# A change to a kernel

A Trainium2 kernel in Tile for eight cores. Each change is traced through the code before it is run; then its result is given, and at the end why.

## The inputs

From the reference program:

~~~python
kernel_name = 'mk_macaron_d1_jaxref_r8_9f22a4'
_drawn_inputs = setup_float32
def setup_float32(seed: int=0):
    np.random.seed(seed)
    _w = jnp.asarray
    def _L0_attn_setup():
        import jax, jax.numpy as jnp
        import numpy as np
        N_HEAD = 32
        ROPE_BASE = 10000.0
        def _rope_cos_sin(T, n_elem, dtype):
            theta = 1.0 / ROPE_BASE ** (jnp.arange(0, n_elem, 2, dtype=dtype) / n_elem)
            seq_idx = jnp.arange(T, dtype=dtype)
            idx_theta = jnp.outer(seq_idx, theta)
            idx_theta2 = jnp.concatenate([idx_theta, idx_theta], axis=-1)
            return (jnp.cos(idx_theta2), jnp.sin(idx_theta2))
        def _apply_rope(x, cos, sin):
            d2 = x.shape[-1] // 2
            rot = jnp.concatenate([-x[..., d2:], x[..., :d2]], axis=-1)
            return x * cos + rot * sin
        key = jax.random.key(0)
        k1, k2, k3, k4 = jax.random.split(key, 4)
        B, T, C = (1, 256, 512)
        s_in = 1.0 / np.sqrt(C)
        return {'x': jax.random.normal(k1, (B, T, C), jnp.float32), 'w_attn': jax.random.normal(k2, (3 * C, C), jnp.float32) * s_in, 'w_proj': jax.random.normal(k3, (C, C), jnp.float32) * s_in, 'adapter_wte': jax.random.normal(k4, (10, C), jnp.float32), 'gating': jnp.ones((1,), jnp.float32)}
    _L0_attn_in = _L0_attn_setup()
    def _L0_ffn_setup():
        import jax, jax.numpy as jnp
        import numpy as np
        HIDDEN = 512
        INTER = 1376
        def _ternary_quantize(w):
            scale = jnp.mean(jnp.abs(w))
            return jnp.clip(jnp.round(w / scale), -1.0, 1.0) * scale
        key = jax.random.key(0)
        kx, kg, ku, kd = jax.random.split(key, 4)
        x = jax.random.normal(kx, (2, 256, HIDDEN), dtype=jnp.float32)
        w_gate = _ternary_quantize(jax.random.normal(kg, (INTER, HIDDEN), dtype=jnp.float32) * 0.02)
        w_up = _ternary_quantize(jax.random.normal(ku, (INTER, HIDDEN), dtype=jnp.float32) * 0.02)
        w_down = _ternary_quantize(jax.random.normal(kd, (HIDDEN, INTER), dtype=jnp.float32) * 0.02)
        return {'x': x, 'w_gate': w_gate, 'w_up': w_up, 'w_down': w_down}
    _L0_ffn_in = _L0_ffn_setup()
    _d = {'L0_attn_x': _L0_attn_in['x'], 'L0_attn_w_attn': _L0_attn_in['w_attn'], 'L0_attn_w_proj': _L0_attn_in['w_proj'], 'L0_attn_adapter_wte': _L0_attn_in['adapter_wte'], 'L0_attn_gating': _L0_attn_in['gating'], 'L0_ffn_w_gate': _L0_ffn_in['w_gate'], 'L0_ffn_w_up': _L0_ffn_in['w_up'], 'L0_ffn_w_down': _L0_ffn_in['w_down']}
    _x0 = _d['L0_attn_x']
    _d['L0_attn_x'] = jax.random.normal(jax.random.fold_in(jax.random.key(0), 1), (4, 512, 512), dtype=_x0.dtype)
    del _x0
    return _d
def setup_float32(seed=0):
    import zlib
    import numpy as np
    out = dict(_drawn_inputs(seed))
    spreads = {}
    factors = {}
    for name, (base, spread) in spreads.items():
        noise = np.random.default_rng([zlib.crc32(name.encode()), seed]).standard_normal(out[name].shape)
        drawn = base * np.exp(spread * noise) if base else spread * noise
        out[name] = jnp.asarray(drawn.astype(out[name].dtype))
    for name, factor in factors.items():
        out[name] = (out[name] * factor).astype(out[name].dtype)
    return out
def setup_inputs():
    return {k: jnp.asarray(v).astype(jnp.bfloat16) for k, v in setup_float32(0).items()}
~~~

## The kernel

This version passes the check below. Lines that stand in the diff are not repeated here, as marked.

~~~python
import numpy as np
import ml_dtypes
import concourse.bass as bass
import concourse.tile as tile
from concourse import mybir
from concourse.libnrt import (
    PhysicalAddress,
    get_dma_mask_from_physical,
    logical_to_physical_core_id,
)
BF = mybir.dt.bfloat16
F32 = mybir.dt.float32
I8 = mybir.dt.int8
ALU = mybir.AluOpType
AF = mybir.ActivationFunctionType
AX = mybir.AxisListType
HF = 0.5 - 2.0**-17
I_TILES = [i * 128 for i in range(8)] + [992, 1120, 1248]
def input_shard_spec():
    return {"L0_attn_x": (("core_a", "core_b"), None, None)}
def _consts():
    ident = np.eye(128)
    r = np.arange(128)
    hr, jr = r // 32, r % 32
    rsum = (hr[:, None] == hr[None, :]) & (jr[:, None] % 16 == jr[None, :] % 16)
    dup = (hr[:, None] == hr[None, :]) & (jr[:, None] == jr[None, :] % 16)
    mav = (r[:, None] // 16) == (r[None, :] // 16)
    tri = r[None, :] >= r[:, None]
    sel = np.zeros((128, 128))
    for a in range(10):
        sel[a, a::16] = 1
    mak = np.zeros((128, 4, 16))
    for h in range(4):
        mak[32 * h : 32 * h + 32, h, 0:10] = 1
    ones = np.zeros((128, 2, 32))
    ones[:, 0, 0:16] = 1
    ones[:, 1, 16:32] = 1
    theta = 1.0 / 10000.0 ** (np.arange(0, 16, 2, dtype=np.float32) / np.float32(16))
    ang = np.outer(np.arange(512, dtype=np.float32), theta.astype(np.float32)).astype(np.float32)
    ang = np.concatenate([ang, ang], -1)
    cos, sin = np.cos(ang).T, np.sin(ang).T
    sgn = np.where(np.arange(16) < 8, -1.0, 1.0)[:, None]
    cs = np.tile(np.concatenate([cos, sin * sgn], 0), (4, 1))
    parts = [ident, rsum, dup, mav, tri, sel, mak.reshape(128, 64), ones.reshape(128, 64), cs]
    names = ["ident", "rsum", "dup", "mav", "tri", "sel", "mak", "ones", "cs"]
    offs, o = {}, 0
    for n, p in zip(names, parts):
        offs[n] = (o, o + p.shape[1])
        o += p.shape[1]
    return np.concatenate([p.astype(np.float32) for p in parts], 1).astype(ml_dtypes.bfloat16), offs
def kernel(tc, ins, outs):
    nc = tc.nc
    x, w_attn, w_proj = ins["L0_attn_x"], ins["L0_attn_w_attn"], ins["L0_attn_w_proj"]
    adapter, gating = ins["L0_attn_adapter_wte"], ins["L0_attn_gating"]
    w_gate, w_up, w_down = ins["L0_ffn_w_gate"], ins["L0_ffn_w_up"], ins["L0_ffn_w_down"]
    out = outs[0]
    cdata, coff = _consts()
    cdram = nc.inline_tensor(cdata, name="cdata")
    from contextlib import ExitStack
# ... lines 60 to 66 stand in the diff
        def T(shape, dt=BF, name=None):
            return P.tile(shape, dt, name=name)
        xn_in = [T([128, 2, 4, 128], name=f"xn_in{p}") for p in range(2)]
        y_in = [T([128, 2, 2, 128], name=f"y_in{p}") for p in range(2)]
        every = [T([128, 8, 512], name=f"every{p}") for p in range(2)]
        consts = T([128, cdata.shape[1]], name="consts")
        cid = coff["rsum"][0]
        def C(n, rows=128):
# ... lines 75 to 90 stand in the diff
        def load_gu(i0, i1):
            for w, t in ((w_gate, wgT), (w_up, wuT)):
                nc.sync.dma_start_transpose(out=t[:, :, i0:i1], in_=w[i0:i1, :])
        def load_d(a, n):
            i0 = I_TILES[a]
            nc.sync.dma_start_transpose(out=wdT[:, a : a + n, :], in_=w_down[:, i0 : i0 + n * 128])
        load_gu(0, 256)
        load_gu(256, 768)
        load_d(0, 4)
        load_gu(768, 1376)
# ... lines 101 to 131 stand in the diff
            rs = W.tile([128, 1], F32, name="rs")
            xn = W.tile([128, 512], BF, name="xn")
            nc.vector.bn_stats(out=st[:], in_=src)
# ... lines 135 to 149 stand in the diff
                    for k in range(4):
                        nc.tensor.matmul(
                            ps[:, a, w, :],
                            lhsT=wt[:, k, i0 : i0 + 128],
                            rhs=xnT(k),
                            start=k == 0,
# ... lines 156 to 201 stand in the diff
                        rhs=wdT[:, it, :],
# ... lines 203 to 220 stand in the diff
                shared_outs=[t[:] for t in (*xn_in, *y_in, *every)],
                sems=6,
            )
        )
        def me(arm):
            lg = arm.logical
            base = lg - lg % 8
            phys = lambda r: logical_to_physical_core_id(base + r, arm.node_id_4, trn_type="TRN2")
            return lg % 8, phys
        def masks(ps, pds):
            taken, res = 0, []
            per = 16 // len(pds)
            for pd in pds:
                free = get_dma_mask_from_physical(ps, pd) & ~taken
                mine = [e for e in range(16) if free >> e & 1][:per]
                assert len(mine) == per, (ps, pd, free)
                m = sum(1 << e for e in mine)
                taken |= m
                res.append(m)
            return res
        def transfer(src, dst, pd, mask, sem):
            pa = PhysicalAddress.from_phys(pd)
            return bass.RemoteDMATransfer(
                dma_engine_mask=mask,
                srcs=[src],
                dsts=[bass.Dst(dst, rid=pa.rid, pnc=pa.pnc, write_sem=sem)],
            )
        def pair_send(parts, sem, acquire):
            for arm in tc.SwitchCoreId([mybir.EngineType.Pool], n=128):
                rank, phys = me(arm)
                h = rank % 2
                ps = phys(rank)
                members = [rank - h, rank - h + 1]
                ms = masks(ps, [phys(m) for m in members])
                trs = []
                for dh, (m, mask) in enumerate(zip(members, ms)):
                    src, dst = parts(h, dh)
                    trs.append(transfer(src, dst, phys(m), mask, sem.sem))
# ... lines 259 to 357 stand in the diff
                for g in range(4):
                    nc.tensor.matmul(
                        ps[:, b, 4 * g : 4 * g + 4, :],
                        lhsT=qp[:, g, (2 * p + b) * 128 : (2 * p + b + 1) * 128],
                        rhs=akb[:, g],
                        start=True,
                        stop=True,
                    )
            s = ps[:].rearrange("p b h a -> p (b h) a")[:, :, 0:10]
            mx = W.tile([128, 32], F32, name="amx")
            e = W.tile([128, 32, 10], F32, name="aexp")
            nc.vector.tensor_reduce(out=mx[:], in_=s, axis=AX.X, op=ALU.max)
# ... lines 370 to 511 stand in the diff
                rank, phys = me(arm)
                if rank != 0:
                    ps, pd = phys(rank), phys(0)
                    cc.remote_dma_fused(
                        [transfer(fin[:, p, :], every[p][:, rank], pd, get_dma_mask_from_physical(ps, pd), cc.sems[4 + p].sem)]
                    )
                else:
                    n_eng = sum(bin(get_dma_mask_from_physical(phys(r), phys(0))).count("1") for r in range(1, 8))
                    cc.wait_inc(cc.sems[4 + p], n_eng, acquire=[every[p][:]])
            nc.sync.dma_start(out=out[0, 256 * p : 256 * p + 128, :], in_=fin[:, p, :])
# ... lines 522 to 540 stand in the diff
~~~

## The check

Each version is built for the chip and then run in the instruction-level simulator with its race detector on. The run must end, and the outputs must be finite and agree with the reference within bounds. A version can fail by a data race, a semaphore race, a deadlock, NaN or inf, wrong values, a read of memory that it has not written, or a refusal by the build. The simulator fills memory that was never written with NaN and refuses most reads of bytes that still belong to an earlier tile. Tile gives a tile its slot at its first write; tiles of one tag take their slots in the order in which the code first writes them, while other ready work may be reordered; a deadlock over slots is found when the kernel is built. The race detector takes semaphore waits and drains, with what follows from them, as order. Queue order serves between TensorE's matmuls and transposes, except in the row-tile case below; on another engine it does not order a compute instruction's write after an earlier compute instruction's read, whatever the distance. It also counts as data races, when nothing orders them, two engines on one PSUM bank and 32-partition quadrant, reads included; two matmuls from different row tiles of one tiling mode into one bank and quadrant; and two Pool instructions in which different Q7 cores both read or both write the same 16 partitions, the cores being counted from each operand's start partition. A wait on an engine's compute instruction covers its earlier compute instructions. Most reads of SBUF or PSUM bytes last written under another tensor's name are refused, padding included.

## Change 1, to the kernel above

~~~diff
--- before.py
+++ after.py
@@ -60,7 +60,18 @@
     with ExitStack() as es:
         P = es.enter_context(tc.sbuf_pool(name="persist", bufs=1))
         W = es.enter_context(tc.sbuf_pool(name="work", bufs=2))
-        W3 = es.enter_context(tc.sbuf_pool(name="work3", bufs=3))
+        PR = es.enter_context(tc.sbuf_pool(name="probs", bufs=12))
+        es.enter_context(
+            tc.manual_schedule(
+                engines={
+                    mybir.EngineType.PE,
+                    mybir.EngineType.Activation,
+                    mybir.EngineType.DVE,
+                    mybir.EngineType.Pool,
+                    mybir.EngineType.SP,
+                }
+            )
+        )
         pT = es.enter_context(tc.psum_pool(name="pT", bufs=2))
         pS = es.enter_context(tc.psum_pool(name="pS", bufs=2))
         pC = es.enter_context(tc.psum_pool(name="pC", bufs=2))
@@ -75,16 +86,19 @@
             a, b = coff[n]
             return consts[0:rows, a:b]
         ident = C("ident")
+        wrm = T([128, 512], name="wrm")
+        nc.vector.memset(wrm[:], 0.0)
+        neghalf = T([128, 1], F32, name="neghalf")
+        nc.vector.memset(neghalf[:], -0.5)
+        nhf = T([128, 1], F32, name="nhf")
+        nc.vector.memset(nhf[:], -HF)
+        dummy = T([1, 1], F32, name="dummy")
         ha = nc.scalar.partition_id() % 2
         xt = T([128, 2, 512], name="xt")
         for p in range(2):
             nc.scalar.dma_start(out=xt[:, p, :], in_=x[0, bass.ds(ha * 128 + p * 256, 128), :])
         nc.scalar.dma_start(out=consts[:, 0:cid], in_=cdram[:, 0:cid])
-        nc.scalar.dma_start(out=consts[:, cid:], in_=cdram[:, cid:])
-        ad = T([10, 512], name="ad")
-        nc.scalar.dma_start(out=ad[:], in_=adapter[:, :])
-        gt = T([128, 1], name="gt")
-        nc.scalar.dma_start(out=gt[:], in_=gating.rearrange("(a b) -> a b", a=1).broadcast_to([128, 1]))
+        nc.scalar.activation(out=dummy[:], in_=neghalf[0:1, :], func=AF.Silu)
         wgT = T([128, 4, 1376], name="wgT")
         wuT = T([128, 4, 1376], name="wuT")
         wdT = T([128, 11, 512], name="wdT")
@@ -101,31 +115,19 @@
         load_d(4, 4)
         load_d(8, 3)
         hs = nc.sync.partition_id() % 2
-        waT = T([128, 3, 4, 256], name="waT")
-        for w in range(3):
-            nc.sync.dma_start_transpose(
-                out=waT[:, w, :, :], in_=w_attn[bass.ds(hs * 256 + w * 512, 256), :]
-            )
-        wpT = T([128, 4, 512], name="wpT")
-        last_tr = nc.sync.dma_start_transpose(out=wpT[:], in_=w_proj[:, :])
-        nc.gpsimd.memset(wdT[0:32, 8, :], 0.0)
-        neghalf = T([128, 1], F32, name="neghalf")
-        nc.vector.memset(neghalf[:], -0.5)
-        dummy = T([1, 1], F32, name="dummy")
-        nc.scalar.activation(out=dummy[:], in_=neghalf[0:1, :], func=AF.Silu)
-        cnt = [0]
-        def evac(o, i, eng=None, scale=None):
-            cnt[0] += 1
-            e = eng or ("v" if cnt[0] % 3 else "s")
-            if e == "v":
-                if scale is None:
-                    nc.vector.tensor_copy(out=o, in_=i)
-                else:
-                    nc.vector.tensor_scalar(o, i, scale, None, op0=ALU.mult)
-            elif scale is None:
-                nc.scalar.copy(out=o, in_=i)
-            else:
-                nc.scalar.mul(out=o, in_=i, mul=scale)
+        wa = T([128, 3, 2, 512], name="wa")
+        for w in (1, 2, 0):
+            nc.sync.dma_start(
+                out=wa[:, w],
+                in_=w_attn[bass.ds(hs * 256 + w * 512, 256), :].rearrange("(b p) c -> p b c", p=128),
+            )
+        wp = T([128, 4, 512], name="wp")
+        nc.sync.dma_start(out=wp[:], in_=w_proj.rearrange("(b p) c -> p b c", p=128))
+        nc.sync.dma_start(out=consts[:, cid:], in_=cdram[:, cid:])
+        ad = T([10, 512], name="ad")
+        nc.sync.dma_start(out=ad[:], in_=adapter[:, :])
+        gt = T([128, 1], name="gt")
+        nc.sync.dma_start(out=gt[:], in_=gating.rearrange("(a b) -> a b", a=1).broadcast_to([128, 1]))
         def layernorm_T(src, dst):
             st = W.tile([128, 6], F32, name="st")
             mv = W.tile([128, 2], F32, name="mv")
@@ -135,15 +137,21 @@
             nc.vector.bn_aggr(out=mv[:], in_=st[:])
             nc.vector.tensor_scalar(rs[:], mv[:, 1:2], 1e-5, None, op0=ALU.add)
             nc.gpsimd.tensor_tensor(out=rs[:], in0=rs[:], in1=neghalf[:], op=ALU.pow)
-            nc.vector.tensor_scalar(
-                xn[:], src, mv[:, 0:1], rs[:], op0=ALU.subtract, op1=ALU.mult
-            )
+            yield
+            nc.vector.tensor_scalar(xn[:], src, mv[:, 0:1], rs[:], op0=ALU.subtract, op1=ALU.mult)
             ps = pT.tile([128, 4, 128], BF, name="ptx", tag="pT")
             for k in range(4):
                 nc.tensor.transpose(ps[:, k, :], xn[:, k * 128 : k * 128 + 128], ident)
-            evac(dst, ps[:], "v")
-        def ffn_mm(pool, tag, its, xnT, nt):
-            ps = pool.tile([128, len(its), 2, nt], F32, name="gu", tag=tag)
+            yield
+            nc.vector.tensor_copy(out=dst, in_=ps[:])
+        def run(*gens):
+            gens = list(gens)
+            while gens:
+                for g in list(gens):
+                    if next(g, StopIteration) is StopIteration:
+                        gens.remove(g)
+        def ffn_mm(its, xnT, nt):
+            ps = pS.tile([128, len(its), 2, nt], F32, name="gu", tag="pS")
             for a, it in enumerate(its):
                 i0 = I_TILES[it]
                 for w, wt in enumerate((wgT, wuT)):
@@ -156,46 +164,49 @@
                             stop=k == 3,
                         )
             return ps
-        def ffn_act(ps, its, nt, iq, tanh, pool_clip):
+        def ffn_act(ps, its, nt):
             q = len(its)
             shp = [128, q, nt]
             nm = f"{q * nt}"
             s = W.tile(shp, F32, name="silu", tag="silu" + nm)
             v = W.tile(shp, F32, name="vv", tag="vv" + nm)
-            g, u = ps[:, :, 0, :], ps[:, :, 1, :]
-            if tanh:
-                nc.scalar.activation(out=s[:], in_=g, func=AF.Tanh, scale=1.0 / 256)
-                nc.vector.scalar_tensor_tensor(out=s[:], in0=s[:], scalar=1.0, in1=g, op0=ALU.add, op1=ALU.mult)
-                nc.vector.scalar_tensor_tensor(
-                    out=v[:], in0=s[:], scalar=0.5 / 128, in1=u, op0=ALU.mult, op1=ALU.mult
-                )
-            else:
-                nc.scalar.activation(out=s[:], in_=g, func=AF.Silu, scale=1.0 / 128)
-                nc.vector.tensor_tensor(out=v[:], in0=s[:], in1=u, op=ALU.mult)
             c = W.tile(shp, F32, name="clip", tag="clip" + nm)
             w8 = W.tile(shp, I8, name="w8", tag="w8" + nm)
-            ce = nc.gpsimd if pool_clip else nc.vector
-            ce.tensor_scalar(c[:], v[:], -HF, HF, op0=ALU.max, op1=ALU.min)
-            nc.vector.tensor_tensor(out=w8[:], in0=v[:], in1=c[:], op=ALU.subtract)
-            nc.scalar.mul(out=iq[:, its[0] : its[0] + q, :], in_=w8[:], mul=128.0)
-            return s
-        def ffn_out(ps, resid, dst):
-            c = W.tile([128, 512], F32, name="clip2", tag="clip2")
-            w8 = W.tile([128, 512], I8, name="w82", tag="w82")
-            nc.vector.tensor_scalar(c[:], ps, -HF, HF, op0=ALU.max, op1=ALU.min)
-            nc.vector.tensor_tensor(out=w8[:], in0=ps, in1=c[:], op=ALU.subtract)
+            g, u = ps[:, :, 0, :], ps[:, :, 1, :]
+            nc.scalar.activation(out=s[:], in_=g, func=AF.Silu, scale=1.0 / 128)
+            nc.vector.tensor_tensor(out=v[:], in0=s[:], in1=u, op=ALU.mult)
+            nc.vector.tensor_scalar(c[:], v[:], -HF, 0.0, op0=ALU.add, op1=ALU.max)
+            nc.vector.scalar_tensor_tensor(out=w8[:], in0=v[:], scalar=HF, in1=c[:], op0=ALU.add, op1=ALU.min)
+            return w8
+        def ffn_conv(w8, its, iq):
+            nc.scalar.mul(out=iq[:, its[0] : its[0] + len(its), :], in_=w8[:], mul=128.0)
+        def ffn_out(ps, resid, dst, n=512):
+            c = W.tile([128, n], F32, name="clip2", tag=f"clip2{n}")
+            w8 = W.tile([128, n], I8, name="w82", tag=f"w82{n}")
+            nc.scalar.activation(out=c[:], in_=ps, func=AF.Relu, bias=nhf[:], scale=1.0)
+            nc.vector.scalar_tensor_tensor(out=w8[:], in0=ps, scalar=HF, in1=c[:], op0=ALU.add, op1=ALU.min)
             nc.vector.scalar_tensor_tensor(out=dst, in0=w8[:], scalar=0.5, in1=resid, op0=ALU.mult, op1=ALU.add)
         IT_PAIRS = [[0, 1], [2, 3], [4, 5], [6, 7], [8, 9], [10]]
-        IT_QUADS = [[0, 1, 2, 3], [4, 5, 6, 7], [8, 9, 10]]
+        IT_QUADS = [[0, 1, 2, 3], [4, 5, 6, 7], [8, 9], [10]]
+        warm = pS.tile([128, 512], F32, name="warm", tag="pS")
+        for i in range(12):
+            nc.tensor.matmul(warm[:], lhsT=wrm[:, 0:128], rhs=wrm[:], start=True, stop=True)
         xnT1 = T([128, 4, 2, 128], name="xnT1")
+        run(*[layernorm_T(xt[:, p, :], xnT1[:, :, p, :]) for p in range(2)])
+        nc.gpsimd.memset(every[0][:].bitcast(F32), 0.0)
+        nc.gpsimd.memset(every[1][:].bitcast(F32), 0.0)
+        vz = T([128, 4, 16, 32], name="vz")
+        nc.gpsimd.memset(vz[:].bitcast(F32), 0.0)
+        pa = [T([128, 32, 16], name=f"pa{p}") for p in range(2)]
         for p in range(2):
-            layernorm_T(xt[:, p, :], xnT1[:, :, p, :])
+            nc.gpsimd.memset(pa[p][:].bitcast(F32), 0.0)
+        nc.gpsimd.memset(wdT[0:32, 8, :], 0.0)
         iq1 = T([128, 11, 256], name="iq1")
         x1 = T([128, 2, 512], F32, name="x1")
         acc = [pC.tile([128, 512], F32, name=f"down{t}", tag="pC") for t in range(2)]
         def down1(its):
-            for it in its:
-                for t in range(2):
+            for t in range(2):
+                for it in its:
                     nc.tensor.matmul(
                         acc[t][:],
                         lhsT=iq1[:, it, t * 128 : t * 128 + 128],
@@ -203,18 +214,17 @@
                         start=it == 0,
                         stop=it == 10,
                     )
+        w8s = []
         for i, its in enumerate(IT_PAIRS):
-            ps = ffn_mm(pS, "pS", its, lambda k: xnT1[:, k, :, :], 256)
+            ps = ffn_mm(its, lambda k: xnT1[:, k, :, :], 256)
+            w8s.append(ffn_act(ps, its, 256))
+            if i >= 1:
+                ffn_conv(w8s[i - 1], IT_PAIRS[i - 1], iq1)
             if i >= 2:
                 down1(IT_PAIRS[i - 2])
-            s_last = ffn_act(ps, its, 256, iq1, False, False)
-        nc.scalar.activation(out=dummy[:], in_=s_last[0:1, 0, 0:1], func=AF.Exp)
+        ffn_conv(w8s[5], IT_PAIRS[5], iq1)
         down1(IT_PAIRS[4])
         down1(IT_PAIRS[5])
-        for t in range(2):
-            ffn_out(acc[t][:], xt[:, t, :], x1[:, t, :])
-        for t in every:
-            nc.gpsimd.memset(t[:].bitcast(F32), 0.0)
         cc = es.enter_context(
             tc.collective(
                 replica_groups=[list(range(8))],
@@ -259,99 +269,130 @@
                 cc.remote_dma_fused(trs)
             cc.wait_inc(sem, 16, acquire=[acquire])
         xnT2 = [T([128, 4, 128], name=f"xnT2{p}") for p in range(2)]
-        for p in range(2):
-            layernorm_T(x1[:, p, :], xnT2[p][:])
+        def ln2(p):
+            ffn_out(acc[p][:], xt[:, p, :], x1[:, p, :])
+            yield from layernorm_T(x1[:, p, :], xnT2[p][:])
             pair_send(lambda h, dh: (xnT2[p][:], xn_in[p][:, h]), cc.sems[p], xn_in[p][:])
+            yield
+        run(ln2(0), ln2(1))
+        nc.scalar.activation(out=dummy[:], in_=neghalf[0:1, :], func=AF.Exp)
         wqkT = T([128, 4, 2, 4, 4, 32], name="wqkT")
-        for w in range(2):
-            dst = wqkT[:, :, w].rearrange("p k g h d -> p k (g h) d")
-            sv = waT[:, w].rearrange("p k (h d) -> p k h d", d=16)
-            e = nc.vector.tensor_copy if w == 0 else nc.gpsimd.tensor_copy
-            for k in range(4):
-                e(out=dst[:, k, :, 0:16], in_=sv[:, k])
-                e(out=dst[:, k, :, 16:24], in_=sv[:, k, :, 8:16])
-                e(out=dst[:, k, :, 24:32], in_=sv[:, k, :, 0:8])
-        wvT = waT[:, 2]
+        wvT = T([128, 4, 256], name="wvT")
+        wpT = T([128, 4, 512], name="wpT")
+        def wa_T(w, cp):
+            ps = pS.tile([128, 2, 4, 128], BF, name="ptw", tag="pS")
+            for b in range(2):
+                for k in range(4):
+                    nc.tensor.transpose(ps[:, b, k, :], wa[:, w, b, k * 128 : k * 128 + 128], ident)
+            for b in range(2):
+                if w == 2:
+                    cp(out=wvT[:, :, b * 128 : b * 128 + 128], in_=ps[:, b])
+                    continue
+                dst = wqkT[:, :, w, 2 * b : 2 * b + 2].rearrange("p k g h d -> p k (g h) d")
+                sv = ps[:, b].rearrange("p k (h d) -> p k h d", d=16)
+                cp(out=dst[:, :, :, 0:16], in_=sv)
+                cp(out=dst[:, :, :, 16:24], in_=sv[:, :, :, 8:16])
+                cp(out=dst[:, :, :, 24:32], in_=sv[:, :, :, 0:8])
+        wa_T(1, nc.scalar.copy)
+        wa_T(0, nc.vector.tensor_copy)
+        wa_T(2, nc.scalar.copy)
+        def wp_T():
+            for o in range(2):
+                ps = pT.tile([128, 4, 2, 128], BF, name="ptwp", tag="pT")
+                for b in range(2):
+                    for k in range(4):
+                        nc.tensor.transpose(ps[:, k, b, :], wp[:, 2 * o + b, k * 128 : k * 128 + 128], ident)
+                nc.vector.tensor_copy(
+                    out=wpT[:, :, o * 256 : o * 256 + 256], in_=ps[:].rearrange("p k b o -> p k (b o)")
+                )
+                yield
         adT = T([128, 4, 10], name="adT")
-        ps = pT.tile([128, 4, 16], BF, name="ptad", tag="pT")
-        for kc in range(4):
-            nc.tensor.transpose(ps[:, kc, 0:10], ad[:, kc * 128 : kc * 128 + 128], ident[0:10, 0:10])
-        evac(adT[:], ps[:, :, 0:10], "v")
         ak2 = T([128, 4, 10], name="ak2")
-        psk = pT.tile([128, 4, 10], F32, name="psk", tag="pT")
-        for g in range(4):
+        akb = T([128, 4, 4, 16], name="akb")
+        av = T([10, 256], name="av")
+        avb = T([128, 2, 128], name="avb")
+        def adapter_kv():
+            ps = pT.tile([128, 4, 16], BF, name="ptad", tag="pT")
             for kc in range(4):
-                nc.tensor.matmul(
-                    psk[:, g, :],
-                    lhsT=wqkT[:, kc, 1, g].rearrange("p h d -> p (h d)"),
-                    rhs=adT[:, kc, :],
-                    start=kc == 0,
-                    stop=kc == 3,
+                nc.tensor.transpose(ps[:, kc, 0:10], ad[:, kc * 128 : kc * 128 + 128], ident[0:10, 0:10])
+            nc.vector.tensor_copy(out=adT[:], in_=ps[:, :, 0:10])
+            yield
+            psk = pT.tile([128, 4, 10], F32, name="psk", tag="pT")
+            for g in range(4):
+                for kc in range(4):
+                    nc.tensor.matmul(
+                        psk[:, g, :],
+                        lhsT=wqkT[:, kc, 1, g].rearrange("p h d -> p (h d)"),
+                        rhs=adT[:, kc, :],
+                        start=kc == 0,
+                        stop=kc == 3,
+                    )
+            nc.vector.tensor_copy(out=ak2[:], in_=psk[:])
+            yield
+            psv = pT.tile([128, 256], F32, name="psv", tag="pT")
+            for kc in range(4):
+                nc.tensor.matmul(psv[0:10], lhsT=adT[:, kc, :], rhs=wvT[:, kc], start=kc == 0, stop=kc == 3)
+            nc.vector.tensor_copy(out=av[:], in_=psv[0:10])
+            yield
+            psk2 = pT.tile([128, 4, 10], F32, name="psk2", tag="pT")
+            nc.tensor.matmul(psk2[:], lhsT=C("dup"), rhs=ak2[:], start=True, stop=True)
+            nc.vector.memset(akb[:], 0.0)
+            for g in range(4):
+                nc.vector.tensor_tensor(
+                    out=akb[:, g, :, 0:10],
+                    in0=psk2[:, g, :].unsqueeze(1).broadcast_to([128, 4, 10]),
+                    in1=C("mak").rearrange("p (h a) -> p h a", h=4)[:, :, 0:10],
+                    op=ALU.mult,
                 )
-        evac(ak2[:], psk[:], "v")
-        psk2 = pT.tile([128, 4, 10], F32, name="psk2", tag="pT")
-        nc.tensor.matmul(psk2[:], lhsT=C("dup"), rhs=ak2[:], start=True, stop=True)
-        akb = T([128, 4, 4, 16], name="akb")
-        for g in range(4):
-            nc.vector.memset(akb[:, g], 0.0)
+            yield
+            psv2 = pT.tile([128, 2, 128], F32, name="psv2", tag="pT")
+            nc.tensor.matmul(psv2[:], lhsT=C("sel", 10), rhs=av[:], start=True, stop=True)
             nc.vector.tensor_tensor(
-                out=akb[:, g, :, 0:10],
-                in0=psk2[:, g, :].unsqueeze(1).broadcast_to([128, 4, 10]),
-                in1=C("mak").rearrange("p (h a) -> p h a", h=4)[:, :, 0:10],
-                op=ALU.mult,
-            )
-        psv = pT.tile([128, 256], F32, name="psv", tag="pT")
-        for kc in range(4):
-            nc.tensor.matmul(psv[0:10], lhsT=adT[:, kc, :], rhs=wvT[:, kc], start=kc == 0, stop=kc == 3)
-        av = T([10, 256], name="av")
-        evac(av[:], psv[0:10], "v")
-        psv2 = pT.tile([128, 2, 128], F32, name="psv2", tag="pT")
-        nc.tensor.matmul(psv2[:], lhsT=C("sel", 10), rhs=av[:], start=True, stop=True)
-        avb = T([128, 2, 128], name="avb")
-        nc.vector.tensor_tensor(
-            out=avb[:], in0=psv2[:], in1=C("mav").unsqueeze(1).broadcast_to([128, 2, 128]), op=ALU.mult
-        )
+                out=avb[:], in0=psv2[:], in1=C("mav").unsqueeze(1).broadcast_to([128, 2, 128]), op=ALU.mult
+            )
+            yield
         qp = T([128, 4, 512], name="qp")
         kd = T([128, 4, 512], name="kd")
-        vz = T([128, 4, 16, 32], name="vz")
-        nc.gpsimd.memset(vz[:], 0.0)
-        pa = T([128, 32, 16], name="pa")
-        nc.gpsimd.memset(pa[:], 0.0)
         ones = C("ones").rearrange("p (a b) -> p a b", a=2)
-        def qkv(p):
+        tri = C("tri")
+        yT = [T([128, 2, 2, 128], name=f"yT{p}") for p in range(2)]
+        paT = [T([128, 2, 256], name=f"paT{p}") for p in range(2)]
+        def vproj(p):
             xi = xn_in[p]
-            tok = slice(p * 256, p * 256 + 256)
             for b in range(2):
                 ps = pT.tile([128, 8, 2, 16], F32, name="psv_", tag="pT")
                 for kc in range(4):
-                    nc.tensor.matmul(
-                        ps[:], lhsT=xi[:, b, kc, :], rhs=wvT[:, kc], start=kc == 0, stop=kc == 3
-                    )
-                kb = 2 * p + b
-                dst = vz[:, kb].rearrange("p (a b) d -> p a b d", b=2)
+                    nc.tensor.matmul(ps[:], lhsT=xi[:, b, kc, :], rhs=wvT[:, kc], start=kc == 0, stop=kc == 3)
+                dst = vz[:, 2 * p + b].rearrange("p (a b) d -> p a b d", b=2)
                 for eo in range(2):
-                    evac(dst[:, :, eo, eo * 16 : eo * 16 + 16], ps[:, :, eo, :], "v")
+                    nc.vector.tensor_copy(out=dst[:, :, eo, eo * 16 : eo * 16 + 16], in_=ps[:, :, eo, :])
+                yield
+        def qk(p, gg):
+            xi = xn_in[p]
+            tok = slice(p * 256, p * 256 + 256)
             cs2 = C("cs")[:, tok].unsqueeze(1).broadcast_to([128, 2, 256])
-            for gg in range(0, 4, 2):
-                for w in (1, 0):
-                    ps = pT.tile([128, 2, 256], F32, name="psqk", tag="pT")
-                    for g in range(2):
-                        for kc in range(4):
-                            nc.tensor.matmul(
-                                ps[:, g, :],
-                                lhsT=wqkT[:, kc, w, gg + g].rearrange("p h d -> p (h d)"),
-                                rhs=xi[:, :, kc, :],
-                                start=kc == 0,
-                                stop=kc == 3,
-                            )
-                    if w == 0:
-                        nc.vector.tensor_tensor(out=qp[:, gg : gg + 2, tok], in0=ps[:], in1=cs2, op=ALU.mult)
-                    else:
-                        kr = W.tile([128, 2, 256], BF, name="kr")
-                        nc.vector.tensor_tensor(out=kr[:], in0=ps[:], in1=cs2, op=ALU.mult)
-                        ps2 = pT.tile([128, 2, 256], F32, name="pskd", tag="pT")
-                        nc.tensor.matmul(ps2[:], lhsT=C("rsum"), rhs=kr[:], start=True, stop=True)
-                        nc.scalar.copy(out=kd[:, gg : gg + 2, tok], in_=ps2[:])
+            kr = None
+            for w in (1, 0):
+                ps = pT.tile([128, 2, 256], F32, name="psqk", tag="pT")
+                for g in range(2):
+                    for kc in range(4):
+                        nc.tensor.matmul(
+                            ps[:, g, :],
+                            lhsT=wqkT[:, kc, w, gg + g].rearrange("p h d -> p (h d)"),
+                            rhs=xi[:, :, kc, :],
+                            start=kc == 0,
+                            stop=kc == 3,
+                        )
+                if w == 0:
+                    nc.vector.tensor_tensor(out=qp[:, gg : gg + 2, tok], in0=ps[:], in1=cs2, op=ALU.mult)
+                else:
+                    kr = W.tile([128, 2, 256], BF, name="kr")
+                    nc.vector.tensor_tensor(out=kr[:], in0=ps[:], in1=cs2, op=ALU.mult)
+                yield
+            ps2 = pT.tile([128, 2, 256], F32, name="pskd", tag="pT")
+            nc.tensor.matmul(ps2[:], lhsT=C("rsum"), rhs=kr[:], start=True, stop=True)
+            nc.scalar.copy(out=kd[:, gg : gg + 2, tok], in_=ps2[:])
+            yield
         def adapter_attn(p):
             ps = pT.tile([128, 2, 16, 16], F32, name="psas", tag="pT")
             for b in range(2):
@@ -370,142 +411,135 @@
             nc.vector.tensor_tensor(
                 out=e[:], in0=s, in1=mx[:].unsqueeze(2).broadcast_to([128, 32, 10]), op=ALU.subtract
             )
+            yield
             nc.scalar.activation(out=e[:], in_=e[:], func=AF.Exp, scale=512.0**-0.5)
             sm = W.tile([128, 32], F32, name="asum")
+            yield
             nc.vector.tensor_reduce(out=sm[:], in_=e[:], axis=AX.X, op=ALU.add)
             nc.vector.reciprocal(out=sm[:], in_=sm[:])
             nc.vector.tensor_scalar(sm[:], sm[:], gt[:], None, op0=ALU.mult)
             nc.vector.tensor_tensor(
-                out=pa[:, :, 0:10], in0=e[:], in1=sm[:].unsqueeze(2).broadcast_to([128, 32, 10]), op=ALU.mult
-            )
+                out=pa[p][:, :, 0:10], in0=e[:], in1=sm[:].unsqueeze(2).broadcast_to([128, 32, 10]), op=ALU.mult
+            )
+            yield
             pst = pT.tile([128, 2, 2, 128], BF, name="ptpa", tag="pT")
             for b in range(2):
                 for c in range(2):
                     nc.tensor.transpose(
                         pst[:, c, b, :],
-                        pa[:, b * 16 + c * 8 : b * 16 + c * 8 + 8, :].rearrange("p h a -> p (h a)"),
+                        pa[p][:, b * 16 + c * 8 : b * 16 + c * 8 + 8, :].rearrange("p h a -> p (h a)"),
                         ident,
                     )
-            paT = W.tile([128, 2, 256], BF, name="paT")
-            evac(paT[:], pst[:].rearrange("p c b q -> p c (b q)"), "v")
-            return paT
-        tri = C("tri")
-        def nosync(after, before):
-            tc.add_manual_dep(
-                after.ins,
-                before.ins.name,
-                mybir.DependencyInfo(mybir.DependencyClass.NoSync, mybir.DependencyReason.DATA),
-                reason="accumulation start",
-            )
-        def attention(p, yT):
-            q0 = 256 * p
+            nc.vector.tensor_copy(out=paT[p][:], in_=pst[:].rearrange("p c b q -> p c (b q)"))
+            yield
+        def scores(p, c, m, un):
+            g, hp = 2 * c + m // 2, m % 2
+            tot = un[-1][3] + un[-1][2]
+            ps = pS.tile([128, 2, 512], F32, name="sc", tag="pS")
+            for kb, qs, n, off in un:
+                for hi in range(2):
+                    j = 2 * hp + hi
+                    rows = slice(32 * j, 32 * j + 32)
+                    nc.tensor.matmul(
+                        ps[:, hi, off : off + n],
+                        lhsT=kd[rows, g, kb * 128 : kb * 128 + 128],
+                        rhs=qp[rows, g, 256 * p + qs : 256 * p + qs + n],
+                        start=True,
+                        stop=True,
+                        tile_position=(32 * j, 0),
+                    )
+            pr = PR.tile([128, 2, 512], BF, name="pr")
+            nc.scalar.activation(out=pr[:, :, 0:tot], in_=ps[:, :, 0:tot], func=AF.Exp, scale=0.25)
+            for kb, qs, n, off in un:
+                if kb >= 2 * p:
+                    nc.vector.tensor_tensor(
+                        out=pr[:, :, off : off + 128],
+                        in0=pr[:, :, off : off + 128],
+                        in1=tri.unsqueeze(1).broadcast_to([128, 2, 128]),
+                        op=ALU.mult,
+                    )
+            return pr
+        def pv(p, c, un, prs, nz):
             nkb = 2 * p + 2
-            shapes = (
-                [[(0, 0, 256, 0), (1, 128, 128, 256)]]
-                if p == 0
-                else [[(0, 0, 256, 0), (1, 0, 256, 256)], [(2, 0, 256, 0), (3, 128, 128, 256)]]
-            )
-            state = {}
-            def scores(c, gi, hp, un):
-                g = 2 * c + gi
-                tot = un[-1][3] + un[-1][2]
-                ps = pS.tile([128, 2, 512], F32, name="sc", tag="pS")
-                for kb, qs, n, off in un:
-                    for hi in range(2):
-                        j = 2 * hp + hi
-                        rows = slice(32 * j, 32 * j + 32)
-                        nc.tensor.matmul(
-                            ps[:, hi, off : off + n],
-                            lhsT=kd[rows, g, kb * 128 : kb * 128 + 128],
-                            rhs=qp[rows, g, q0 + qs : q0 + qs + n],
-                            start=True,
-                            stop=True,
-                            tile_position=(32 * j, 0),
-                        )
-                pr = W3.tile([128, 2, 512], BF, name="pr")
-                nc.scalar.activation(out=pr[:, :, 0:tot], in_=ps[:, :, 0:tot], func=AF.Exp, scale=0.25)
-                for kb, qs, n, off in un:
-                    if kb >= 2 * p:
-                        nc.vector.tensor_tensor(
-                            out=pr[:, :, off : off + 128],
-                            in0=pr[:, :, off : off + 128],
-                            in1=tri.unsqueeze(1).broadcast_to([128, 2, 128]),
-                            op=ALU.mult,
-                        )
-                return pr
-            def pv(c, gi, hp, un, pr):
-                if gi == 0 and hp == 0 and un[0][0] == 0:
-                    state["nz"] = pC.tile([128, 2, 256], F32, name="nz", tag="pC")
-                nz = state["nz"]
-                m = 2 * gi + hp
-                rows = slice(32 * m, 32 * m + 32)
-                for kb, qs, n, off in un:
-                    for hi in range(2):
-                        h = 8 * c + 2 * m + hi
-                        for z in range(2):
-                            mm = nc.tensor.matmul(
-                                nz[rows, z, qs : qs + n],
-                                lhsT=ones[:, hi, :] if z else vz[:, kb, h, :],
-                                rhs=pr[:, hi, off : off + n],
+            for kb, qs, n, off in un:
+                for hi in range(2):
+                    for z in range(2):
+                        for m in range(4):
+                            nc.tensor.matmul(
+                                nz[32 * m : 32 * m + 32, z, qs : qs + n],
+                                lhsT=ones[:, hi, :] if z else vz[:, kb, 8 * c + 2 * m + hi, :],
+                                rhs=prs[m][:, hi, off : off + n],
                                 start=kb == 0 and hi == 0 and z == 0,
                                 stop=kb == nkb - 1 and hi == 1,
                                 tile_position=(0, 32 * m),
                                 skip_group_check=True,
                             )
-                            if kb == 0 and hi == 0 and z == 0:
-                                state["first"] = mm
-                            else:
-                                nosync(mm, state["first"])
-            def norm(c):
-                if c == 0:
-                    state["paT"] = adapter_attn(p)
-                nz = state["nz"]
-                ya = pT.tile([128, 256], F32, name="ya", tag="pT")
-                nc.tensor.matmul(ya[:], lhsT=avb[:, c, :], rhs=state["paT"][:, c, :], start=True, stop=True)
-                rz = W.tile([128, 256], F32, name="rz")
-                nc.vector.reciprocal(out=rz[:], in_=nz[:, 1, :])
-                nc.vector.tensor_tensor(out=rz[:], in0=nz[:, 0, :], in1=rz[:], op=ALU.mult)
-                nc.vector.tensor_tensor(
-                    out=yT[:, :, c, :],
-                    in0=rz[:].rearrange("p (b q) -> p b q", b=2),
-                    in1=ya[:].rearrange("p (b q) -> p b q", b=2),
-                    op=ALU.add,
-                )
-            todo = [(c, gi, hp, un) for c in range(2) for gi in range(2) for hp in range(2) for un in shapes]
-            pend = []
+        def norm(p, c, nz):
+            ya = pT.tile([128, 256], F32, name="ya", tag="pT")
+            nc.tensor.matmul(ya[:], lhsT=avb[:, c, :], rhs=paT[p][:, c, :], start=True, stop=True)
+            rz = W.tile([128, 256], F32, name="rz")
+            nc.vector.reciprocal(out=rz[:], in_=nz[:, 1, :])
+            nc.vector.tensor_tensor(out=rz[:], in0=nz[:, 0, :], in1=rz[:], op=ALU.mult)
+            nc.vector.tensor_tensor(
+                out=yT[p][:, :, c, :],
+                in0=rz[:].rearrange("p (b q) -> p b q", b=2),
+                in1=ya[:].rearrange("p (b q) -> p b q", b=2),
+                op=ALU.add,
+            )
+        SHAPES = [
+            [[(0, 0, 256, 0), (1, 128, 128, 256)]],
+            [[(0, 0, 256, 0), (1, 0, 256, 256)], [(2, 0, 256, 0), (3, 128, 128, 256)]],
+        ]
+        batches = [(p, c, un) for p in range(2) for c in range(2) for un in SHAPES[p]]
+        def attention(fill):
+            late, nzs = None, {}
             def flush():
-                u, pr = pend.pop(0)
-                pv(*u, pr)
-                if u[1] == 1 and u[2] == 1 and u[3] is shapes[-1]:
-                    norm(u[0])
-            for u in todo:
-                pr = scores(*u)
-                pend.append((u, pr))
-                if len(pend) > 1:
-                    flush()
+                b, (p, c, un), prs = late
+                if un is SHAPES[p][0]:
+                    nzs[p, c] = pC.tile([128, 2, 256], F32, name="nz", tag="pC")
+                pv(p, c, un, prs, nzs[p, c])
+                if un is SHAPES[p][-1]:
+                    norm(p, c, nzs[p, c])
+                    if c == 1:
+                        send_y(p)
+            for b, (p, c, un) in enumerate(batches):
+                prs = []
+                for m in range(4):
+                    prs.append(scores(p, c, m, un))
+                    fill(b, m)
+                    if m == 1 and late:
+                        flush()
+                late = b, (p, c, un), prs
             flush()
-            return pr
+        def send_y(p):
+            pair_send(lambda h, dh: (yT[p][:, dh], y_in[p][:, h]), cc.sems[2 + p], y_in[p][:])
         x2 = T([128, 2, 512], F32, name="x2")
         fin = T([128, 2, 512], name="fin")
+        xnT3 = [T([128, 4, 128], name=f"xnT3{p}") for p in range(2)]
         def proj_ln(p):
-            pj = pC.tile([128, 512], F32, name="pj", tag="pC")
+            pj = pT.tile([128, 512], F32, name="pj", tag="pT")
             for kc in range(4):
                 nc.tensor.matmul(
                     pj[:], lhsT=y_in[p][:, kc // 2, kc % 2, :], rhs=wpT[:, kc, :], start=kc == 0, stop=kc == 3
                 )
             nc.vector.tensor_tensor(out=x2[:, p, :], in0=pj[:], in1=x1[:, p, :], op=ALU.add)
-            xnT3 = W.tile([128, 4, 128], BF, name="xnT3")
-            layernorm_T(x2[:, p, :], xnT3[:])
-            return xnT3
-        def ffn2(p, xnT3):
+            yield from layernorm_T(x2[:, p, :], xnT3[p][:])
+        def ffn2(p):
             iq2 = W.tile([128, 11, 128], BF, name="iq2")
-            groups = IT_PAIRS if p == 0 else IT_QUADS
-            for its in groups:
-                ps = ffn_mm(pT if p == 0 else pS, "pT" if p == 0 else "pS", its, lambda k: xnT3[:, k, :], 128)
-                ffn_act(ps, its, 128, iq2, p == 0, p == 0)
             ac = pC.tile([128, 512], F32, name="dn2", tag="pC")
-            for it in range(11):
-                nc.tensor.matmul(ac[:], lhsT=iq2[:, it, :], rhs=wdT[:, it, :], start=it == 0, stop=it == 10)
+            def down(its):
+                for it in its:
+                    nc.tensor.matmul(ac[:], lhsT=iq2[:, it, :], rhs=wdT[:, it, :], start=it == 0, stop=it == 10)
+            prev = None
+            for its in IT_QUADS:
+                ps = ffn_mm(its, lambda k: xnT3[p][:, k, :], 128)
+                w8 = ffn_act(ps, its, 128)
+                ffn_conv(w8, its, iq2)
+                if prev:
+                    down(prev)
+                prev = its
+                yield
+            down(prev)
             ffn_out(ac[:], x2[:, p, :], fin[:, p, :])
         def gather(p):
             for arm in tc.SwitchCoreId([mybir.EngineType.Pool], n=128):
@@ -522,19 +556,26 @@
             for r in range(1, 8):
                 t0 = 256 * p + (r % 2) * 128
                 nc.sync.dma_start(out=out[r // 2, t0 : t0 + 128, :], in_=every[p][:, r, :])
-        yT = [T([128, 2, 2, 128], name=f"yT{p}") for p in range(2)]
-        def send_y(p):
-            pair_send(lambda h, dh: (yT[p][:, dh], y_in[p][:, h]), cc.sems[2 + p], y_in[p][:])
-        qkv(0)
-        attention(0, yT[0])
-        qkv(1)
-        send_y(0)
-        last = attention(1, yT[1])
-        xnT3 = proj_ln(0)
-        ffn2(0, xnT3)
-        nc.scalar.activation(out=dummy[:], in_=last[0:1, 0, 0:1], func=AF.Silu)
-        send_y(1)
+        def chain(*gs):
+            for g in gs:
+                yield from g
+        run(adapter_kv())
+        run(qk(0, 0))
+        run(vproj(0))
+        first = chain(qk(0, 2), adapter_attn(0), qk(1, 0), vproj(1), qk(1, 2), wp_T(), adapter_attn(1))
+        nfill = [0]
+        def fill(b, m):
+            n = 1 if b else 1
+            if b >= 5 and m == 0:
+                run(proj_ln(0))
+            for _ in range(n):
+                next(first, None)
+        attention(fill)
+        for _ in first:
+            pass
+        nc.scalar.activation(out=dummy[:], in_=neghalf[0:1, :], func=AF.Silu)
+        run(ffn2(0))
+        run(proj_ln(1))
         gather(0)
-        xnT3 = proj_ln(1)
-        ffn2(1, xnT3)
+        run(ffn2(1))
         gather(1)
~~~

### Trace

1. The diff, hunk by hunk.
- Pools: `W3` becomes `PR` (tag `pr`, 12 slots), and `manual_schedule` covers all five engines.
- Setup: `wrm`, `neghalf`, `nhf` and `dummy` move or are new. Part of `consts`, plus `ad` and `gt`, move to SP. `wa` and `wp` are plain loads where there were transposing loads.
- `layernorm_T` becomes a generator. `ffn_mm` always uses `pS`. The clip has a new formula, and `ffn_conv` is separate.
- Warm matmuls go to `pS`. Memsets of `every`, `vz` and `pa` come earlier. `down1` is reordered.
- `ln2`, `wa_T`, `wp_T`, `adapter_kv`, `vproj`, `qk` and `adapter_attn` become helpers or generators on `pT`/`pS`. `paT` and `yT` are persistent pairs.
- `scores`, `pv` and `norm` are split, and `attention(fill)` runs six batches.
- `proj_ln` uses `pT`, and `ffn2` uses `pS`. The tail is a `chain` with one step per `fill`.

2. PSUM. The largest `pS` tile is `sc` [128,2,512] F32, 4 KiB or 2 banks, times 2 slots: 4 banks. `gu` with four tiles at nt=128 is 4·2·128·4 = 4 KiB. The largest `pT` tile is 2 KiB (`psqk`, `ptwp`), giving 2 banks. `pC` is 2 banks. The total is 8 of 8, so it fits.

3. Slots in program order. `run` of two `layernorm_T` generators holds two `ptx` tiles over a yield, and `pT` has 2 slots. `st`, `mv`, `rs` and `xn` have 2 slots each. In the first FFN, trip 2 writes the third `w8`, and its slot belongs to `w8s[0]`, converted in trip 1 by `ffn_conv(w8s[i - 1], ...)`. The same holds at trip 5: it needs the slot of `w8s[3]`, converted in trip 4. At most 8 `pr` tiles are live against 12 slots. No cycle appears here.

4. SBUF is roughly 126 KiB persistent, about 42 KiB work and 24 KiB `pr`. That is about 192 KiB against about 208 KiB usable, so space is not close to deciding.

5. Clip formula. `c = max(v - HF, 0)` and `w8 = min(v + HF, c)`. For v=2, c is about 1.5 and the result about 1.5. For v=0.2, min(0.7, 0) = 0. For v=-2, min(-1.5, 0) = -1.5. This equals v minus its clamp. The ScalarE form takes bias `nhf`, memset to -HF before use. Equivalent.

6. `pv` accumulation. Does the new m-innermost order break the written bits? `nz` is one 2 KiB bank, and each m writes quadrant m. The start at kb=0, hi=0, z=0 clears only that quadrant's bits (the Trainium skill's PSUM page: a zero region is bank × quadrants written). z=1 then finds clear bits and overwrites. PE order is fixed by the manual schedule. Closed by `start=kb == 0 and hi == 0 and z == 0`.

7. `scores` row tiles. j = 2·hp+hi, and hi selects `ps[:, hi, ...]`, 512 F32 = one bank. The two row tiles of one call write different banks. A slot returns to the next use only after the Exp read it. Closed.

8. `adapter_kv` runs completely before attention. `wqkT` and `wvT` are filled by `wa_T(1)`, `wa_T(0)` and `wa_T(2)` before it. `ones`, `tri` and `rsum` come from the SP load of `consts[:, cid:]`. Writers precede readers.

9. The chain, counted in yields. `qk` yields inside `for w in (1, 0)` twice and once after the `kd` copy: 3. `adapter_attn` yields after the subtract, after allocating `sm`, after writing `pa[p]`, and after writing `paT[p]`: 4. `vproj` yields 2 and `wp_T` 2. The steps are therefore:
- 1–3 `qk(0,2)`
- 4–7 `adapter_attn(0)`, with `paT[0]` written in step 7
- 8–10 `qk(1,0)`, with `qp` for tokens 256–511 written in step 9
- 11–12 `vproj(1)`
- 13–15 `qk(1,2)`
- 16–17 `wp_T`
- 18–21 `adapter_attn(1)`, with `paT[1]` written in step 21.

10. The fills. `n = 1 if b else 1` is always one, so after `fill(b, m)` the chain has done 4b+m+1 steps. Batches are b0 (0,0), b1 (0,1), b2 and b3 (1,0), b4 and b5 (1,1). Batch 0 reads g=0,1 of half 0, written by `run(qk(0, 0))`. Batch 1 starts after 4 steps and reads g=2,3, ready at step 3. Both are good.

11. Is `paT[0]` written before `norm(0, 0, ...)`? `flush` runs at m==1 of batch 1, after `fill(1, 1)`: 4+1+1 = 6 steps. Batch 0 is both `SHAPES[0][0]` and `SHAPES[0][-1]`, so this flush calls `pv` and then `norm(p, c, nzs[p, c])`. `norm` issues `nc.tensor.matmul(ya[:], lhsT=avb[:, c, :], rhs=paT[p][:, c, :], ...)`. Step 6 ended at the yield after `out=pa[p][:, :, 0:10]`. The only writer, `nc.vector.tensor_copy(out=paT[p][:], ...)`, belongs to step 7, run by `fill(1, 2)`.

12. Could another writer or a reordering save it? `paT = [T([128, 2, 256], name=f"paT{p}") ...]` is a fresh persistent tile. The early memsets cover `every`, `vz`, `pa` and a strip of `wdT`, not `paT`. The later copy is traced as a write after this read, so dependency tracking keeps it behind. PE order is fixed too. The matmul reads a tile that no instruction has written, on every core.

13. Batch 2. `scores(1, 0, 0, ...)` comes after 8 steps and reads `qp[rows, 0, 256:512]`. Its write is step 9, so a second unwritten read follows. `kd` blocks 0 and 1 are present. At b2, m=1, after 9 steps, `qp` is ready.

14. Later places. Batch 3 starts after 12 steps, with `kd` half 1 for g=0,1 from step 10: good. Batch 4 starts after 16 steps, with g=2,3 from step 15: good. `norm(1, 0, ...)` runs in the flush at b4, m=1 after 18 steps, while `paT[1]` comes at step 21: a third unwritten read. `proj_ln(0)` at b5 comes after 20 steps with `wpT` done at step 17, and `send_y(0)` was issued at b2, m=1: good.

15. Weighing. Slots, banks and written bits close. The first fault met is the read of `paT[0]` in `norm(0, 0)`, one fill step too early and certain on every schedule. The early `qp` and `paT[1]` reads follow. Never-written memory holds NaN in the simulator, so NaN is the alternative symptom. The forecast is that the unwritten read itself is what gets reported, at the build or at that matmul.

Verdict before the run: it reads memory that it has not written, or goes out of bounds (chance of passing: 3 in 100).

### Result

The version read memory that it had not written, or went out of bounds.

~~~text
concourse.bass_interp.WorkerFailure: Worker process crashed during simulation: 1 (exit code 1), 2 (exit code 1), 3 (exit code 1), 4 (exit code 1), 5 (exit code 1), 6 (exit code 1), 7 (exit code 1), 8 (exit code 1)
Worker 1 raised RuntimeError: Attempt to read data for sbuf tensor paT0_746 (id: 89) accessed memory that's uninitialized
(The other workers' errors are in this exception's `raised`, and on stderr.)
~~~

## Trying a fix

Steps 10 to 12 already found this: `paT0_746` is `paT[0]`, read by `norm(0, 0, ...)` after six chain steps while its writer is step seven, and all eight workers fail alike. The change's `n = 1 if b else 1` sets that pace; it likewise starves the `qp` and `paT[1]` reads of steps 13 and 14.

~~~diff
--- before.py
+++ after.py
@@ -566,5 +566,5 @@
         nfill = [0]
         def fill(b, m):
-            n = 1 if b else 1
+            n = 1 if b else 2
             if b >= 5 and m == 0:
                 run(proj_ln(0))
~~~

Two steps per fill in batch 0 give 8 steps by its end. The first `norm` then follows step 10 against 7, batch 2 starts after 12 against 9, and `norm(1, 0, ...)` follows step 22 against 21. The chain keeps its order, and no generator in it holds a `pT` tile over a yield, so slots and space stay as they were. What remains is a hidden fault in the later attention, the projection or the gathers, which the first run never reached. Chance of passing: 86 in 100.

The patched version passed the check.

The pass confirms the pacing cause and cures the fault; the patched version was not run on a chip. The first try's "all eight workers fail alike" says too much: eight crashes are listed, but only worker 1's error text is printed. Four chain steps move forward into batch 0, so no filler is left after `fill(4, 0)`. The margin for `paT[1]` is one step. The single edit also covers the places of steps 13 and 14.

## Why change 1 failed

The rule is program order in the code: a tile must be written by an instruction traced before its read, since dependency tracking orders only against writes already traced. Before the change, `norm` called `adapter_attn(p)` itself when `c == 0`, and `qkv(1)` came whole before `attention(1, yT[1])`.

A chip would be harmed too: by the code, the matmul would take whatever bytes stood in `paT[0]`, and the adapter term would be wrong.

The trace in hindsight. Steps 9 to 11 decided it, and the recount agrees: 3+4+3+2+3+2+4 = 21 steps. One sentence of step 3 is false: trip 5 of the first FFN has `its` equal to `[10]`, so its `w8` takes the tag `w8256` and not `w8512`, and it needs no slot of `w8s[3]`. It is trip 4 that needs the slot of `w8s[2]`, converted in trip 3, so the conclusion that no cycle appears stands. The result settles the choice left open in step 15: the unwritten read itself is reported. The failing run stopped before the early reads of steps 13 and 14, so it did not test them. The patched version has neither: step 9 falls in `fill(1, 0)`, and step 21 in `fill(4, 0)`, before the flush of batch 4. Slots, banks and written bits closed in steps 2, 3, 6 and 7, and the patched version keeps those lines.

To carry over. When producers become generators advanced a fixed number of steps from a consumer loop, number every yield and compare each tile's write step with the steps done at its first read, since a read traced before its write gets no protecting dependency.
